# A change to a kernel

A Trainium2 kernel in raw Bass. Each change is traced through the code before it is run; then its result is given, and at the end why.

## The inputs

From the reference program:

~~~python
kernel_name = 'mk_decoder_preln_d2_seqx_r4_8b5846'
~~~

The reference program's inputs, by name, type and shape:

~~~text
x: float32 [16, 112, 256]
ctx_512: float32 [16, 375, 128]
L0_attn_W1_q: float32 [64, 256]
L0_attn_W2_q: float32 [64, 256]
L0_attn_W1_k: float32 [64, 256]
L0_attn_W2_k: float32 [64, 256]
L0_attn_W_v: float32 [256, 256]
L0_attn_b_v: float32 [256]
L0_attn_W_out: float32 [256, 256]
L0_attn_b_out: float32 [256]
L0_xattn_Wq: float32 [256, 256]
L0_xattn_bq: float32 [256]
L0_xattn_Wk: float32 [128, 256]
L0_xattn_bk: float32 [256]
L0_xattn_Wv: float32 [128, 256]
L0_xattn_bv: float32 [256]
L0_xattn_Wo: float32 [256, 256]
L0_xattn_bo: float32 [256]
L0_ffn_Wr: float32 [256, 8]
L0_ffn_br: float32 [8]
L0_ffn_W1: float32 [8, 256, 1024]
L0_ffn_b1: float32 [8, 1024]
L0_ffn_W2: float32 [8, 1024, 256]
L0_ffn_b2: float32 [8, 256]
L1_attn_Wq: float32 [256, 256]
L1_attn_Wk: float32 [256, 256]
L1_attn_Wv: float32 [256, 256]
L1_attn_Wg: float32 [256, 256]
L1_attn_Wo: float32 [256, 256]
L1_attn_lepe_w: float32 [256, 1, 5]
L1_attn_lepe_b: float32 [256]
L1_xattn_Wq: float32 [256, 256]
L1_xattn_Wkv: float32 [512, 128]
L1_xattn_Wo: float32 [256, 256]
L1_ffn_router_W: float32 [256, 8]
L1_ffn_router_b: float32 [8]
L1_ffn_W1: float32 [8, 256, 1024]
L1_ffn_b1: float32 [8, 1024]
L1_ffn_W2: float32 [8, 1024, 256]
L1_ffn_b2: float32 [8, 256]
~~~

## The kernel

This version passes the check below. Parts that the changes do not touch are left out, as marked.

~~~python
import math
from contextlib import ExitStack
import numpy as np
import concourse.bass as bass
from concourse import mybir
F32 = mybir.dt.float32
BF16 = mybir.dt.bfloat16
I32 = mybir.dt.int32
ALU = mybir.AluOpType
ACT = mybir.ActivationFunctionType
AX = mybir.AxisListType.X
NB, S, D = 16, 112, 256
# ... lines 13 to 16 left out
P = 128
NE, FF = 8, 1024
FJ = FF // P
LN_EPS = 1e-5
PLUCKER_SCALE = 6.0 ** -0.5
# ... lines 22 to 24 left out
MH, MD = 8, 32
TAPS = 5
SLOTS = 128
# ... lines 28 to 30 left out
QUADS = H // 4
# ... lines 32 to 37 left out
    def sb(self, name, shape, dt=F32):
        return self.ctx.enter_context(self.nc.sbuf_tensor(f"{self.name}_{name}", shape, dt))
    def ps(self, name, shape, dt=F32):
        return self.ctx.enter_context(self.nc.psum_tensor(f"{self.name}_ps_{name}", shape, dt))
    def sem(self, *names):
        made = [self.nc.alloc_semaphore(f"{self.name}_{n}") for n in names]
        self.sems += made
        return made if len(made) > 1 else made[0]
# ... lines 46 to 49 left out
def reused(eng, sem, n):
    if not isinstance(n, int) or n > 0:
        eng.wait_ge(sem, n)
# ... lines 53 to 67 left out
    def sb(name, shape, dt=F32):
        return ctx.enter_context(nc.sbuf_tensor(name, shape, dt))
    g = Kept()
    g.x = sb("x", [S, NB, D])
    g.mv = sb("mv", [S, NB, 2])
    g.rstd = sb("rstd", [S, NB])
    g.x_new = sb("x_new", [S, D])
    g.x_stats = sb("x_stats", [S, 6])
    g.x_mv = sb("x_mv", [S, 2])
    g.nhalf = sb("nhalf", [S, 2 * NB])
    g.ident = sb("ident", [P, P])
    g.ones = sb("ones", [P, P])
# ... lines 80 to 89 left out
    g.rows = sb("rows", [1, 2, D])
    g.bv = sb("bv", [P, 4])
    g.bvb = sb("bvb", [P, 4, S])
    g.w_l1 = sb("w_l1", [P, 2, 4, D])
    g.wo_l1 = sb("wo_l1", [P, 2, D])
    g.lepe = sb("lepe", [P, 2, TAPS + 1])
    g.rope = sb("rope", [S, 2, D])
# ... lines 97 to 103 left out
    MT, most = NT // SLOTS, expert_tiles(2)
# ... lines 105 to 110 left out
    g.before = sb("before", [S, S])
# ... lines 112 to 115 left out
def row_scales(pool, g, s_rstd):
    for n in range(4):
        rows = slice(4 * n, 4 * n + 4)
# ... lines 119 to 121 left out
def layer_norm(dve, g, out, b):
    return dve.tensor_scalar(out, g.x[:, bass.ds(b, 1), :], g.mv[:, bass.ds(b, 1), 0], g.rstd[:, bass.ds(b, 1)],
                             ALU.subtract, ALU.mult)
def add_to_x(dve, g, ps, b, s_x):
    xb = g.x[:, bass.ds(b, 1), :]
    new, stats, mv = g.x_new[:, :], g.x_stats[:, :], g.x_mv[:, :]
# ... lines 128 to 135 left out
def load_constants(sp, g, A):
    for n in range(4):
        rows = slice(4 * n, 4 * n + 4)
# ... lines 139 to 162 left out
def line_attention(nc, g, A):
    ph = Phase(nc, "line")
    C2 = 2 * H
    VB = 4
    xn = ph.sb("xn", [S, D])
    xT = ph.sb("xT", [P, 2, S])
# ... lines 169 to 173 left out
    sq = ph.sb("sq", [S, C2, 6])
    ss = ph.sb("ss", [S, 2, C2])
    inv = ph.sb("inv", [S, 2, C2])
# ... lines 177 to 182 left out
    mask = ph.sb("mask", [S, 4 * S], BF16)
    identb = ph.sb("identb", [S, S], BF16)
# ... lines 185 to 192 left out
    bs = ph.ps("s", [P, 4, 512])
    O = b_out[0:S, :].rearrange("q (h e) -> q h e", h=H)
    rstd, x_normed, x_turned, x_t, projected = ph.sem("rstd", "xnormed", "xturned", "x_t", "projected")
    points, v_copied, products, chain = ph.sem("points", "v_copied", "products", "chain")
    inv_done, q_ready, k_ready = ph.sem("inv", "q_ready", "k_ready")
    q_turned, k_turned, q_t, k_t = ph.sem("q_turned", "k_turned", "q_t", "k_t")
    scored, rooted, exped, valued, u_copied, u_turned = ph.sem("scored", "rooted", "exped", "valued", "u_copied", "u_turned")
    sums, normed, o_turned, o_t, out_made = ph.sem("sums", "normed", "o_turned", "o_t", "out_made")
    x_based, x_summed, x_stats = ph.sem("x_based", "x_summed", "x_stats")
    set_v, set_p, mask_set = ph.sem("set_v", "set_p", "mask_set")
    ident_set, half_set, x_read, x_known = ph.sem("ident_set", "half_set", "x_read", "x_known")
    spread, crow_made, crow_set = ph.sem("spread", "crow_made", "crow_set")
    def on(b):
        return 0 <= b < NB
    with nc.Block() as block:
# ... lines 208 to 211 left out
        def _(pe):
            def values(b):
                pe.wait_ge(exped, 2 * b + 2)
                reused(pe, u_copied, b)
                for c in range(4):
                    for j in range(4):
                        last = pe.matmul(b_val[32 * j:32 * j + HD + 1, c * S:(c + 1) * S], v[:, b % VB, 4 * c + j, :],
                                         e[:, j, c * S:(c + 1) * S], start=True, stop=True)
                last.then_inc(valued, 1)
# ... lines 221 to 244 stand in the diff
                                         lqT[32 * j:32 * j + 32, c, :], start=False, stop=True, skip_group_check=True)
# ... lines 246 to 252 stand in the diff
                last.then_inc(o_turned, 1)
            def out_product(b):
                pe.wait_ge(o_t, b + 1)
                for c in range(2):
                    last = pe.matmul(b_out[0:S, 0:D], aoT[:, c, :], g.wo_l0[:, c, :], start=(c == 0), stop=(c == 1))
                last.then_inc(out_made, 1)
            def project(b):
                pe.wait_ge(x_t, b + 1)
                reused(pe, v_copied, b)
                if b == 0:
                    pe.wait_ge(g.line_in, 16 * LINE_DMAS)
                for c in range(2):
                    last = pe.matmul(b_proj[0:S, :], xT[:, c, :], g.w_l0[:, c, :], start=(c == 0), stop=(c == 1))
                last.then_inc(projected, 1)
# ... lines 267 to 272 stand in the diff
            def constant_row():
                pe.wait_ge(spread, 1)
                for c in range(2):
# ... lines 276 to 302 stand in the diff
                act.wait_ge(valued, b + 1)
                reused(act, u_turned, b)
                act.activation(uT[:, :], b_val[:, 0:4 * S], ACT.Copy).then_inc(u_copied, 1)
            def x_copy(b):
                act.wait_ge(x_turned, b + 1)
                reused(act, projected, b)
                act.activation(xT[:, :, :].rearrange("p c t -> p (c t)"), b_turn[:, 0:2 * S], ACT.Copy).then_inc(x_t, 1)
            def q_copy(b):
                act.wait_ge(q_turned, b + 1)
                reused(act, scored, b)
                act.activation(lqT[:, :, :].rearrange("p c t -> p (c t)"), bs[:, 0, 0:4 * S], ACT.Copy).then_inc(q_t, 1)
            def ao_copy(b):
                act.wait_ge(o_turned, b + 1)
                reused(act, out_made, b)
                act.activation(aoT[:, :, :].rearrange("p c t -> p (c t)"), b_turn[:, 2 * S:4 * S], ACT.Copy).then_inc(o_t, 1)
            def exps(b):
                act.wait_ge(scored, b + 1)
                reused(act, valued, b)
                for i in range(2):
                    act.activation(e[:, 2 * i:2 * i + 2, :], bs[0:S, 2 * i:2 * i + 2, 0:4 * S], ACT.Exp,
                                   scale=PLUCKER_SCALE / 2).then_inc(rooted, 1)
                for i in range(2):
                    act.wait_ge(rooted, 2 * b + i + 1)
                    act.activation(e[:, 2 * i:2 * i + 2, :], e[:, 2 * i:2 * i + 2, :], ACT.Square).then_inc(exped, 1)
            def points_copy(b):
                act.wait_ge(projected, b + 1)
                reused(act, products, 4 * (b - 1))
                made = b_proj[0:S, 0:D].rearrange("t (r n i) -> t r n i", r=2, i=4)
                act.activation(pts[:, b % 2, :, :, 0:4], made, ACT.Copy)
                act.activation(pts[:, b % 2, :, :, 4:6], made[:, :, :, 1:3], ACT.Copy).then_inc(points, 1)
                reused(act, valued, b - VB + 1)
                act.activation(v[:, b % VB, :, 0:HD], b_proj[0:S, D:2 * D].rearrange("t (h e) -> t h e", h=H),
# ... lines 335 to 353 stand in the diff
                reused(dve, x_turned, b)
                dve.wait_ge(rstd, 2 * (b // 4) + 2)
                layer_norm(dve, g, xn[:, :], b).then_inc(x_normed, 1)
            def row_stats(n):
                dve.wait_ge(g.x_in[n], 16)
                for b in range(4 * n, 4 * n + 4):
                    dve.bn_stats(first_stats[:, b, :], g.x[:, b, :]).then_inc(x_read, 1)
                for b in range(4 * n, 4 * n + 4):
                    dve.wait_ge(x_read, b + 1)
                    dve.bn_aggr(g.mv[:, b, :], first_stats[:, b, :]).then_inc(x_known, 1)
            def exterior(b):
# ... lines 365 to 368 left out
                dve.tensor_tensor(m1[:, :, 0:3], p1[:, :, 0:1].to_broadcast(first), p2[:, :, 1:4], ALU.mult).then_inc(products, 1)
                dve.tensor_tensor(m1[:, :, 3:6], p1[:, :, 2:5], p2[:, :, 3:6], ALU.mult).then_inc(products, 1)
                dve.tensor_tensor(m2[:, :, 0:3], p2[:, :, 0:1].to_broadcast(first), p1[:, :, 1:4], ALU.mult).then_inc(products, 1)
                dve.tensor_tensor(m2[:, :, 3:6], p1[:, :, 3:6], p2[:, :, 2:5], ALU.mult).then_inc(products, 1)
# ... lines 373 to 393 left out
            def finish(b):
# ... lines 395 to 400 left out
                dve.bn_aggr(g.mv[:, b, :], stats[:, :]).then_inc(x_stats, 1)
            def normalise(b):
                dve.wait_ge(u_turned, b + 1)
                reused(dve, o_turned, b)
                dve.reciprocal(rs[:, :], O[:, :, HD]).then_inc(sums, 1)
                dve.wait_ge(sums, b + 1)
                dve.tensor_tensor(ao[:, :].rearrange("q (h e) -> q h e", h=H), O[:, :, 0:HD],
                                  rs[:, :].unsqueeze(2).to_broadcast([S, H, HD]), ALU.mult).then_inc(normed, 1)
            row_stats(0)
            dve.memset(v[:, :, :, HD:HD + 1].rearrange("t b h e -> t (b h) e"), 1.0).then_inc(set_v, 1)
            dve.memset(lq[:, :, :], 0.0).then_inc(set_v, 1)
            dve.memset(b_val[:, :], 0.0).then_inc(set_v, 1)
            normed_row(0)
            dve.wait_ge(ident_set, 3)
            dve.tensor_copy(identb[:, :], g.ident[0:S, 0:S]).then_inc(set_v, 1)
            dve.wait_ge(mask_set, 2)
            dve.tensor_copy(mask[:, :], maskf[:, :, :].rearrange("k c q -> k (c q)")).then_inc(set_v, 1)
            dve.wait_ge(g.line_in, 16 * LINE_DMAS)
# ... lines 419 to 442 stand in the diff
                rows = slice(4 * n, 4 * n + 4)
                pool.wait_ge(x_known, 4 * n + 4)
                pool.tensor_scalar(g.rstd[:, rows], g.mv[:, rows, 1], LN_EPS, None, ALU.add).then_inc(rstd, 1)
                pool.wait_ge(rstd, 2 * n + 1)
                pool.tensor_tensor(g.rstd[:, rows], g.rstd[:, rows], g.nhalf[:, 0:4], ALU.pow).then_inc(rstd, 1)
            pool.memset(g.ident[:, :], 0.0).then_inc(ident_set, 1)
            pool.memset(g.ones[:, :], 1.0).then_inc(ident_set, 1)
            pool.memset(g.nhalf[:, :], -0.5).then_inc(half_set, 1)
            pool.wait_ge(ident_set, 1)
            pool.affine_select(g.ident[:, :], g.ident[:, :], [[-1, P]], ALU.not_equal, 1.0, base=0,
                               channel_multiplier=1).then_inc(ident_set, 1)
            pool.wait_ge(half_set, 1)
            group_scales(0)
            pool.memset(maskf[:, :, :], 0.0).then_inc(mask_set, 1)
            pool.wait_ge(mask_set, 1)
# ... lines 458 to 467 stand in the diff
                pool.tensor_tensor(g.x[:, b, :], g.x[:, b, :], g.crow[:, 0, :], ALU.add).then_inc(x_based, 1)
# ... lines 469 to 474 stand in the diff
    PAIRS = H // 2
    RB, VB = 3, 2
    xn = ph.sb("xn", [S, D])
    xT = ph.sb("xT", [P, 2, S])
# ... lines 479 to 482 left out
    qT = ph.sb("qT", [P, RB, QUADS, S])
# ... lines 484 to 500 left out
    bo = ph.ps("o", [P, 512])
# ... lines 502 to 505 left out
    rstd, x_normed, x_turned, x_t, q_made, q_copied = ph.sem("rstd", "xnormed", "xturned", "x_t", "q_made", "q_copied")
    k_made, k_copied, v_made, v_copied = ph.sem("k_made", "k_copied", "v_made", "v_copied")
# ... lines 508 to 511 left out
    shifted, exped, valued, u_copied, u_turned = ph.sem("shifted", "exped", "valued", "u_copied", "u_turned")
    sums, normed, o_turned, o_t, out_made = ph.sem("sums", "normed", "o_turned", "o_t", "out_made")
    x_based, x_summed, x_stats = ph.sem("x_based", "x_summed", "x_stats")
# ... lines 515 to 517 left out
    set_v, ones_first, ones_set, zeros_set, qT_set, v_set, crow_set = ph.sem(
        "set_v", "ones_first", "ones_set", "zeros_set", "qT_set", "v_set", "crow_set")
    K_DMAS, Q_DMAS, NM_DMAS = 2, 3, 4
    def on(b):
        return 0 <= b < NB
# ... lines 523 to 526 left out
    with nc.Block() as block:
# ... lines 528 to 624 left out
            def x_turn(b):
                pe.wait_ge(x_normed, b + 1)
                reused(pe, nm_copied, b - 1)
                for c in range(2):
                    last = pe.transpose(bx[:, c * S:(c + 1) * S], xn[:, c * P:(c + 1) * P], g.ident[0:S, 0:S])
                last.then_inc(x_turned, 1)
# ... lines 631 to 672 left out
            def u_turn(b):
                pe.wait_ge(u_copied, b + 1)
                reused(pe, x_summed, b)
                for n in range(QUADS):
                    last = pe.transpose(bm[0:S, n * P:(n + 1) * P], uT[:, n * S:(n + 1) * S], g.ident[:, :])
                last.then_inc(u_turned, 1)
# ... lines 679 to 683 left out
            def out_product(b):
                pe.wait_ge(o_t, b + 1)
                for c in range(2):
                    last = pe.matmul(bm[0:S, 0:D], aoT[:, 1 - c, :], g.wo_x[:, layer, 1 - c, :], start=(c == 0), stop=(c == 1))
                last.then_inc(out_made, 1)
# ... lines 689 to 765 left out
            def exps(t, slot):
                act.wait_ge(shifted, PAIRS * t + slot + 1)
                reused(act, valued, 4 * t + slot // 2 - 1)
                act.activation(p[slot % 4][:, :, :], bp[0:CT, :, 0:NC3 * S], ACT.Exp).then_inc(exped, 1)
            def x_copy(b):
                act.wait_ge(x_turned, b + 1)
                reused(act, q_made, b)
                act.activation(xT[:, :, :].rearrange("p c t -> p (c t)"), bx[:, 0:2 * S], ACT.Copy).then_inc(x_t, 1)
# ... lines 774 to 838 left out
        def _(dve):
# ... lines 840 to 843 left out
            def normed_row(b):
                if b % 4 == 0:
                    dve.wait_ge(rstd, b // 2 + 2)
                reused(dve, x_turned, b)
                layer_norm(dve, g, xn[:, :], b).then_inc(x_normed, 1)
            def q_copy(b):
# ... lines 850 to 852 left out
                made = bx[:, 0:2 * S].rearrange("p (m t) -> p m t", m=2)
# ... lines 854 to 862 left out
            def normalise(b):
                dve.wait_ge(u_turned, b + 1)
                reused(dve, o_turned, b)
                dve.reciprocal(rs[:, :], O[:, :, HD]).then_inc(sums, 1)
                dve.wait_ge(sums, b + 1)
                dve.tensor_tensor(ao[:, :].rearrange("q (h e) -> q h e", h=H), O[:, :, 0:HD],
                                  rs[:, :].unsqueeze(2).to_broadcast([S, H, HD]), ALU.mult).then_inc(normed, 1)
            def finish(b):
# ... lines 871 to 926 left out
        def _(pool):
# ... lines 928 to 932 left out
            if layer == 0:
                pool.iota(g.em8[:, :, :], [[0, NB], [1, NE]], base=-NE, channel_multiplier=0, allow_small_or_imprecise_dtypes=True)
                for out, pattern, step in ((g.thr[:, :, :], [[0, NE], [SLOTS, NT // SLOTS]], 0), (g.tm[:, :], [[1, expert_tiles(2)]], 0),
                                           (g.part[:, :], [[0, 1]], 1), (g.place[:, :], [[1, SLOTS]], 0), (g.seq[:, :], [[1, NB]], 0)):
                    pool.iota(out, pattern, base=0, channel_multiplier=step, allow_small_or_imprecise_dtypes=True)
# ... lines 938 to 940 left out
                pool.affine_select(g.before[:, :], g.before[:, :], [[1, S]], ALU.is_gt, 0.0, base=0, channel_multiplier=-1)
                pool.wait_ge(crow_set, 1)
            for t in range(-3, NB + 2):
                if on(t - 2):
                    b = t - 2
                    pool.wait_ge(x_stats, 2 * b + 2)
                    pool.tensor_scalar(g.rstd[:, b:b + 1], g.mv[:, b, 1:2], LN_EPS, None, ALU.add).then_inc(x2_scaled, 1)
                    pool.wait_ge(x2_scaled, 2 * b + 1)
                    pool.tensor_tensor(g.rstd[:, b:b + 1], g.rstd[:, b:b + 1], g.nhalf[:, 0:1], ALU.pow).then_inc(x2_scaled, 1)
                if layer == 0 and on(t + 3):
                    pool.wait_ge(x_normed, t + 4)
                    pool.tensor_tensor(g.x[:, t + 3, :], g.x[:, t + 3, :], g.crow[:, 1, :], ALU.add).then_inc(x_based, 1)
    ph.close()
def linear_attention(nc, g):
# ... lines 955 to 1000 stand in the diff
            def queries_keys(b):
                pe.wait_ge(x_t, b + 1)
                reused(pe, roped, 3 * b)
                for c in range(2):
# ... lines 1005 to 1180 stand in the diff
            def row_stats(b):
                dve.wait_ge(x_summed, b + 1)
# ... lines 1183 to 1245 stand in the diff
        self.ph = ph = Phase(nc, f"ew{layer}")
        self.w = ph.sb("w", [P, NW, W_ROW])
        self.second = ph.sb("second", [P, 1])
        self.rows = ph.sb("rows", [P, 2], I32)
# ... lines 1250 to 1252 left out
def route(nc, g, layer, top, wrow, xrow_tile, trow, ew, w_dram):
    ph = Phase(nc, f"rt{layer}")
# ... lines 1255 to 1257 left out
    be = [S, NB, NE]
    eq, cand, oh1, oh2, lg2, rank, rowx, rowy, tmp, exps = [
        ph.sb(n, be) for n in ("eq", "cand", "oh1", "oh2", "lg2", "rank", "rowx", "rowy", "tmp", "exps")]
# ... lines 1261 to 1263 left out
    at = ph.sb("at", [S, 2, 2, NB], I32)
# ... lines 1265 to 1271 left out
    sums = [ph.sb(f"sums{u}", [P, NB // 2 + NB, NE]) for u in range(2)]
# ... lines 1273 to 1281 left out
    bt = ph.ps("t", [P, 512])
# ... lines 1283 to 1289 left out
    lg, em8, thr, tm, part, place, seq, before = g.lg, g.em8, g.thr, g.tm[:, 0:NTILE], g.part, g.place, g.seq, g.before
# ... lines 1291 to 1431 left out
    ph = Phase(nc, f"ex{layer}")
# ... lines 1433 to 1435 left out
    to = ph.sb("to", [P, NW, 1], I32)
    xg = ph.sb("xg", [P, NW, D])
    xT = ph.sb("xT", [P, 2, SLOTS])
    hT = ph.sb("hT", [P, 2, FJ, SLOTS])
    y = ph.sb("y", [P, 2, D])
    bt = ph.ps("t", [P, 512])
# ... lines 1442 to 1444 left out
    x_turned, x_t, h_made, h_act, h_dve, y_made, y_copied = ph.sem(
        "x_turned", "x_t", "h_made", "h_act", "h_dve", "y_made", "y_copied")
# ... lines 1447 to 1580 left out
    ph = Phase(nc, f"cb{layer}")
# ... lines 1582 to 1585 left out
    biased, scaled, x_based, rest, x_summed, x_stats, stored = ph.sem(
        "biased", "scaled", "x_based", "rest", "x_summed", "x_stats", "stored")
# ... lines 1588 to 1621 left out
            def row_stats(b):
                dve.wait_ge(x_summed, b + 1)
                reused(dve, x_stats, 2 * (b - 1))
                dve.bn_stats(stats[:, b % 2, :], g.x[:, b, :]).then_inc(x_stats, 1)
# ... lines 1626 to 1649 left out
def decoder(nc, A, out):
    xn_dram = [nc.dram_tensor(f"xn{l}", (NT, D), F32, kind="Internal").ap() for l in range(2)]
    y_dram = [nc.dram_tensor(f"ys{l}", ((1 + (2 - l) * NB) * S + expert_tiles(2 - l) * SLOTS, D), F32, kind="Internal").ap() for l in range(2)]
# ... lines 1653 to 1669 left out
    inv = 10000.0 ** (-np.arange(0, MD, 2) / MD)
# ... lines 1671 to 1713 left out
~~~

## The check

Each version is built for the chip and then run in the instruction-level simulator with its race detector on. The run must end, and the outputs must be finite and agree with the reference within bounds. A version can fail by a data race, a semaphore race, a deadlock, NaN or inf, wrong values, a read of memory that it has not written, or a refusal by the build. The simulator fills memory that was never written with NaN and refuses most reads of bytes that still belong to an earlier tile.

## Change 1, to the kernel above

~~~diff
--- before.py
+++ after.py
@@ -221,24 +221,27 @@
             def x_turn(b):
                 pe.wait_ge(x_normed, b + 1)
                 reused(pe, x_t, b)
-                reused(pe, o_t, b - 4)
+                reused(pe, o_t, b - 5)
                 for c in range(2):
                     last = pe.transpose(b_turn[:, c * S:(c + 1) * S], xn[:, c * P:(c + 1) * P], g.ident[0:S, 0:S])
                 last.then_inc(x_turned, 1)
             def lines_turn(b):
-                reused(pe, exped, 2 * b)
+                reused(pe, rooted, 2 * b)
                 for n, (lines, ready, turned) in enumerate(((lq, q_ready, q_turned), (lk, k_ready, k_turned))):
                     pe.wait_ge(ready, b + 1)
                     for c in range(4):
                         last = pe.transpose(bs[:, n, c * S:(c + 1) * S],
                                             lines[:, 4 * c:4 * c + 4, :].rearrange("t h e -> t (h e)"), g.ident[0:S, 0:S])
                     last.then_inc(turned, 1)
+            def masks(b, low):
+                if low:
+                    pe.wait_ge(q_t, b + 1)
+                    pe.wait_ge(k_t, b + 1)
+                else:
+                    reused(pe, rooted, 2 * b)
+                for j in ((0, 1) if low else (2, 3)):
+                    pe.matmul(bs[0:S, j, 0:4 * S], identb[:, :], mask[:, :], start=True, stop=True)
             def scores(b):
-                for j in (2, 3, 0, 1):
-                    if j == 0:
-                        pe.wait_ge(q_t, b + 1)
-                        pe.wait_ge(k_t, b + 1)
-                    pe.matmul(bs[0:S, j, 0:4 * S], identb[:, :], mask[:, :], start=True, stop=True)
                 for c in range(4):
                     for j in range(4):
                         last = pe.matmul(bs[0:S, j, c * S:(c + 1) * S], lkT[32 * j:32 * j + 32, c, :],
@@ -246,7 +249,7 @@
                 last.then_inc(scored, 1)
             def ao_turn(b):
                 pe.wait_ge(normed, b + 1)
-                pe.wait_ge(x_t, min(b + 5, NB))
+                pe.wait_ge(x_t, min(b + 6, NB))
                 reused(pe, o_t, b)
                 for c in range(2):
                     last = pe.transpose(b_turn[:, (2 + c) * S:(3 + c) * S], ao[:, c * P:(c + 1) * P], g.ident[0:S, 0:S])
@@ -267,6 +270,8 @@
             def u_turn(b):
                 pe.wait_ge(u_copied, b + 1)
                 reused(pe, x_summed, b)
+                if b == 0:
+                    pe.wait_ge(crow_set, 1)
                 for n in range(4):
                     last = pe.transpose(b_out[0:S, n * P:(n + 1) * P], uT[:, n * S:(n + 1) * S], g.ident[:, :])
                 last.then_inc(u_turned, 1)
@@ -276,27 +281,30 @@
                     pe.matmul(b_out[0:S, 0:D], g.bvb[:, c, :], g.wo_l0[:, c, :], start=(c == 0), stop=False)
                 pe.matmul(b_out[0:S, 0:D], g.ones[0:1, 0:S], g.rows[0:1, 0, :], start=False, stop=True).then_inc(crow_made, 1)
             pe.wait_ge(ident_set, 3)
-            for t in range(NB + 5):
-                if on(t - 3):
-                    values(t - 3)
-                if on(t):
-                    x_turn(t)
-                if on(t - 2):
-                    lines_turn(t - 2)
-                if on(t - 4):
-                    ao_turn(t - 4)
-                if on(t - 2):
-                    scores(t - 2)
-                if on(t - 4):
-                    out_product(t - 4)
+            x_turn(0)
+            for t in range(NB + 4):
                 if on(t):
                     project(t)
+                if on(t + 1):
+                    x_turn(t + 1)
                 if t == 0:
                     constant_row()
                     pe.wait_ge(set_v, 5)
                     pe.wait_ge(set_p, 2)
+                if on(t - 4):
+                    u_turn(t - 4)
+                if on(t - 2):
+                    lines_turn(t - 2)
+                    masks(t - 2, False)
                 if on(t - 3):
-                    u_turn(t - 3)
+                    values(t - 3)
+                if on(t - 4):
+                    ao_turn(t - 4)
+                if on(t - 2):
+                    masks(t - 2, True)
+                    scores(t - 2)
+                if on(t - 4):
+                    out_product(t - 4)
         @block.scalar
         def _(act):
             def u_copy(b):
@@ -335,19 +343,20 @@
                                ACT.Copy).then_inc(v_copied, 1)
             act.wait_ge(ident_set, 2)
             act.activation(warm[:, :], g.ones[0:S, 0:1], ACT.Exp)
-            for t in range(NB + 5):
+            x_copy(0)
+            for t in range(NB + 4):
+                if on(t - 3):
+                    exps(t - 3)
+                if on(t + 1):
+                    x_copy(t + 1)
+                if on(t - 2):
+                    q_copy(t - 2)
+                if on(t):
+                    points_copy(t)
                 if on(t - 3):
                     u_copy(t - 3)
-                if on(t):
-                    x_copy(t)
-                if on(t - 2):
-                    q_copy(t - 2)
                 if on(t - 4):
                     ao_copy(t - 4)
-                if on(t - 2):
-                    exps(t - 2)
-                if on(t):
-                    points_copy(t)
         @block.vector
         def _(dve):
             def normed_row(b):
@@ -419,24 +428,25 @@
             dve.tensor_copy(g.bvb[:, :, :], g.bv[:, :].unsqueeze(2).to_broadcast([P, 4, S])).then_inc(spread, 1)
             dve.wait_ge(set_v, 5)
             dve.wait_ge(set_p, 2)
+            normed_row(1)
             for t in range(NB + 5):
-                if t < 3:
-                    row_stats(t + 1)
-                if t == 1:
+                if t == 0:
                     dve.wait_ge(crow_made, 1)
                     dve.tensor_copy(g.crow[:, 0, :], b_out[0:S, 0:D]).then_inc(crow_set, 1)
-                if on(t - 1):
-                    exterior(t - 1)
+                if on(t - 5):
+                    finish(t - 5)
+                if on(t - 4):
+                    normalise(t - 4)
                 if on(t - 2):
                     k_copy(t - 2)
-                if on(t + 1):
-                    normed_row(t + 1)
-                if on(t - 4):
-                    finish(t - 4)
+                if on(t + 2):
+                    normed_row(t + 2)
+                if on(t):
+                    exterior(t)
                 if on(t - 1):
                     unit_lines(t - 1)
-                if on(t - 3):
-                    normalise(t - 3)
+                if t % 4 == 0 and t < 12:
+                    row_stats(t // 4 + 1)
         @block.gpsimd
         def _(pool):
             def group_scales(n):
@@ -458,10 +468,7 @@
             pool.affine_select(maskf[:, :, :], maskf[:, :, :], [[0, 4], [1, S]], ALU.is_ge, MASKED, base=0,
                                channel_multiplier=-1).then_inc(mask_set, 1)
             pool.memset(lk[:, :, :], 0.0).then_inc(set_p, 2)
-            for t in range(1, NB + 1):
-                b = t - 1
-                if t < 4:
-                    group_scales(t)
+            for b in range(NB):
                 if b == 0:
                     pool.wait_ge(crow_set, 1)
                 pool.wait_ge(x_normed, b + 1)
@@ -469,6 +476,8 @@
                 pool.wait_ge(chain, 4 * b + 4)
                 reused(pool, k_ready, b - 1)
                 pool.tensor_tensor(inv[:, b % 2], ss[:, b % 2], g.nhalf[:, :], ALU.pow).then_inc(inv_done, 1)
+                if b % 4 == 0 and b < 12:
+                    group_scales(b // 4 + 1)
     ph.close()
 def cross_attention(nc, g, layer, xn_dram):
     ph = Phase(nc, f"xa{layer}")
@@ -955,46 +964,54 @@
     ph = Phase(nc, "lin")
     PAD = TAPS // 2
     HM = MH // 2
-    VW = P + 2 * HM
+    VW = P + 2
+    SIDE = [n for n in range(TAPS) if n != PAD]
     xn = ph.sb("xn", [S, 2, D])
     xT = ph.sb("xT", [P, 2, S])
     t1 = ph.sb("t1", [S, 2 * D])
     t2 = ph.sb("t2", [S, 2 * D])
     qk = ph.sb("qk", [S, 2, 2 * D])
-    v = ph.sb("v", [S, 2, 2, VW])
-    gate = ph.sb("gate", [S, 3, D])
+    v = ph.sb("v", [S, 2, 2, P + 1])
+    vT = ph.sb("vT", [P, 2, 2, S])
+    gate = ph.sb("gate", [P, 3, 2, S])
+    conv = ph.sb("conv", [P, 2, 2, S])
     qT = ph.sb("qT", [P, 2, S])
-    vT = ph.sb("vT", [P, 2, S + 2 * PAD])
-    kv = ph.sb("kv", [P, 2, VW])
-    mask = ph.sb("mask", [P, 2, VW])
-    taps = ph.sb("taps", [P, 2, TAPS + 1, P])
-    lift = ph.sb("lift", [S, D])
+    kd = ph.sb("kd", [P, 2, HM])
+    kv = ph.sb("kv", [P, 2, P])
+    mask = ph.sb("mask", [P, P])
+    sums = ph.sb("sums", [P, 2, 2])
+    shift = ph.sb("shift", [S, NB])
+    den = ph.sb("den", [S, 2, HM])
     inv = ph.sb("inv", [S, 2, HM])
-    o1 = ph.sb("o1", [S, D])
-    o2 = ph.sb("o2", [S, D])
-    o3 = ph.sb("o3", [S, D])
-    og = ph.sb("og", [S, D])
+    wide = ph.sb("wide", [S, 2, HM, MD])
+    numv = ph.sb("numv", [P, 2, S])
+    o1 = ph.sb("o1", [P, 2, S])
+    o2 = ph.sb("o2", [P, 2, S])
     oT = ph.sb("oT", [P, 2, S])
     stats = ph.sb("stats", [S, 6])
-    ba, bqk, bvg, bkv, bt, bnd, bc, bo = [ph.ps(n, [P, 512]) for n in ("a", "qk", "vg", "kv", "t", "nd", "c", "o")]
+    ba, bqk, bv, bvg, bkv, bt, bnd, bo = [ph.ps(n, [P, 512]) for n in ("a", "qk", "v", "vg", "kv", "t", "nd", "o")]
     rstd, x_normed, x_turned, x_t, qk_made, roped, qk_done = ph.sem(
         "rstd", "xnormed", "xturned", "x_t", "qk_made", "roped", "qk_done")
-    vg_made, v_copied, g_copied, v_turned, vT_copied = ph.sem("vg_made", "v_copied", "g_copied", "v_turned", "vT_copied")
-    kv_made, kv_masked, q_turned, q_t, num_made = ph.sem("kv_made", "kv_masked", "q_turned", "q_t", "num_made")
-    conv_made, inverted, divided, lifted, conv_added = ph.sem("conv_made", "inverted", "divided", "lifted", "conv_added")
-    gated, o_turned, o_t, out_made, x_summed, x_stats = ph.sem("gated", "o_turned", "o_t", "out_made", "x_summed", "x_stats")
-    set_v, set_p, mask_set, taps_set, lift_made, lift_set = ph.sem("set_v", "set_p", "mask_set", "taps_set", "lift_made", "lift_set")
+    v_made, v_copied, vg_made, vT_copied, conv_based, g_copied = ph.sem(
+        "v_made", "v_copied", "vg_made", "vT_copied", "conv_based", "g_copied")
+    kv_made, kv_masked, sums_copied, q_turned, q_t, num_made = ph.sem(
+        "kv_made", "kv_masked", "sums_copied", "q_turned", "q_t", "num_made")
+    conv_sum, widened, num_copied, den_added, inverted, spread, divided, conv_added, gated = ph.sem(
+        "conv_sum", "widened", "num_copied", "den_added", "inverted", "spread", "divided", "conv_added", "gated")
+    out_made, x_summed, x_stats = ph.sem("out_made", "x_summed", "x_stats")
+    set_v, set_p, mask_set, shifts = ph.sem("set_v", "set_p", "mask_set", "shifts")
     def on(b):
         return 0 <= b < NB
     def flat(ap):
         return ap.rearrange("p c t -> p (c t)")
-    num = bnd[0:S, 0:2 * VW].rearrange("t (m n) -> t m n", m=2)
+    DEN, INV = 2 * VW, 2 * S
+    made = bkv[:, 0:2 * VW].rearrange("p (m n) -> p m n", m=2)
     with nc.Block() as block:
         @block.tensor
         def _(pe):
             def x_turn(b):
                 pe.wait_ge(x_normed, b + 1)
-                reused(pe, o_t, b - 2)
+                reused(pe, x_t, b)
                 for c in range(2):
                     last = pe.transpose(ba[:, c * S:(c + 1) * S], xn[:, b % 2, :].rearrange("t (p c) -> t c p", c=2)[:, c, :], g.ident[0:S, 0:S])
                 last.then_inc(x_turned, 1)
@@ -1005,176 +1022,200 @@
                     last = pe.matmul(bqk[0:S, :], xT[:, 1 - c, :], g.w_l1[:, 1 - c, 0:2, :].rearrange("p r n -> p (r n)"),
                                      start=(c == 0), stop=(c == 1))
                 last.then_inc(qk_made, 1)
-            def values_gates(b):
+            def values(b):
                 reused(pe, v_copied, b)
+                for c in range(2):
+                    last = pe.matmul(bv[0:S, 0:D], xT[:, c, :], g.w_l1[:, c, 2, :], start=(c == 0), stop=(c == 1))
+                last.then_inc(v_made, 1)
+            def turned_values_gates(b):
+                reused(pe, conv_based, b)
                 reused(pe, g_copied, b)
-                for c in range(2):
-                    last = pe.matmul(bvg[0:S, :], xT[:, c, :], g.w_l1[:, c, 2:4, :].rearrange("p r n -> p (r n)"),
-                                     start=(c == 0), stop=(c == 1))
+                for r in range(2):
+                    for m in range(2):
+                        for c in range(2):
+                            last = pe.matmul(bvg[:, (2 * r + m) * S:(2 * r + m + 1) * S], g.w_l1[:, c, 2 + r, m * P:(m + 1) * P],
+                                             xT[:, c, :], start=(c == 0), stop=(c == 1))
                 last.then_inc(vg_made, 1)
             def keys_values(b):
                 pe.wait_ge(qk_done, b + 1)
                 pe.wait_ge(v_copied, b + 1)
                 if b == 0:
-                    pe.wait_ge(set_v, 2)
+                    pe.wait_ge(set_v, 1)
                 reused(pe, kv_masked, b)
+                reused(pe, sums_copied, b)
+                reused(pe, den_added, b)
                 for m in range(2):
-                    last = pe.matmul(bkv[:, m * VW:(m + 1) * VW], qk[:, b % 2, D + m * P:D + (m + 1) * P], v[:, b % 2, m, :],
+                    pe.matmul(bkv[:, m * VW:m * VW + P + 1], qk[:, b % 2, D + m * P:D + (m + 1) * P], v[:, b % 2, m, :],
+                              start=True, stop=True)
+                for m in range(2):
+                    last = pe.matmul(bkv[:, m * VW + P + 1:m * VW + P + 2], v[:, b % 2, m, 0:P], g.ones[0:S, 0:1],
                                      start=True, stop=True)
                 last.then_inc(kv_made, 1)
             def q_turn(b):
-                pe.wait_ge(vT_copied, b + 1)
+                reused(pe, q_t, b)
                 for m in range(2):
                     last = pe.transpose(bt[:, m * S:(m + 1) * S], qk[:, b % 2, m * P:(m + 1) * P], g.ident[0:S, 0:S])
                 last.then_inc(q_turned, 1)
-            def v_turn(b):
-                pe.wait_ge(v_copied, b + 1)
-                reused(pe, q_t, b)
-                for m in range(2):
-                    last = pe.transpose(bt[:, (2 + m) * S:(3 + m) * S], v[:, b % 2, m, 0:P], g.ident[0:S, 0:S])
-                last.then_inc(v_turned, 1)
-            def convolution(b):
-                pe.wait_ge(vT_copied, b + 1)
-                reused(pe, conv_added, b)
-                for m in range(2):
-                    for n in range(TAPS):
-                        last = pe.matmul(bc[0:S, m * P:(m + 1) * P], vT[:, m, n:n + S], taps[:, m, n, :],
-                                         start=(n == 0), stop=(n == TAPS - 1))
-                last.then_inc(conv_made, 1)
             def numerators(b):
+                pe.wait_ge(q_t, b + 1)
                 pe.wait_ge(kv_masked, b + 1)
-                pe.wait_ge(q_t, b + 1)
                 reused(pe, divided, b)
                 for m in range(2):
-                    pe.matmul(bnd[0:S, m * VW:(m + 1) * VW], qT[:, m, :], kv[:, m, :], start=True, stop=True)
-                    last = pe.matmul(bnd[0:S, m * VW:m * VW + P], g.ones[0:S, 0:S], v[:, b % 2, m, 0:P], start=False, stop=True,
-                                     skip_group_check=True)
+                    pe.matmul(bkv[0:S, DEN + m * HM:DEN + (m + 1) * HM], qT[:, m, :], kd[:, m, :], start=True, stop=True)
+                for m in range(2):
+                    last = pe.matmul(bnd[:, m * S:(m + 1) * S], kv[:, m, :], qT[:, m, :], start=True, stop=True)
                 last.then_inc(num_made, 1)
-            def o_turn(b):
+            def inverse_spread(b):
+                pe.wait_ge(widened, b + 1)
+                pe.wait_ge(num_copied, b + 1)
+                for m in range(2):
+                    last = pe.transpose(bnd[:, INV + m * S:INV + (m + 1) * S],
+                                        wide[:, m].rearrange("t h e -> t (h e)"), g.ident[0:S, 0:S])
+                last.then_inc(spread, 1)
+            def out_product(b):
                 pe.wait_ge(gated, b + 1)
-                pe.wait_ge(x_t, min(b + 3, NB))
-                for c in range(2):
-                    last = pe.transpose(ba[:, (2 + c) * S:(3 + c) * S], og[:, c * P:(c + 1) * P], g.ident[0:S, 0:S])
-                last.then_inc(o_turned, 1)
-            def out_product(b):
-                pe.wait_ge(o_t, b + 1)
                 reused(pe, x_summed, b)
                 for c in range(2):
                     last = pe.matmul(bo[0:S, 0:D], oT[:, c, :], g.wo_l1[:, c, :], start=(c == 0), stop=(c == 1))
                 last.then_inc(out_made, 1)
-            pe.wait_ge(taps_set, 2 * (TAPS + 1))
-            for m in range(2):
-                last = pe.matmul(bo[0:S, m * P:(m + 1) * P], g.ones[:, 0:S], taps[:, m, TAPS, :], start=True, stop=True)
-            last.then_inc(lift_made, 1)
             x_turn(0)
             for t in range(NB + 2):
                 if on(t):
                     queries_keys(t)
+                if on(t - 2):
+                    inverse_spread(t - 2)
                 if on(t - 1):
                     keys_values(t - 1)
                     q_turn(t - 1)
                 if on(t):
-                    values_gates(t)
-                if on(t - 2):
-                    o_turn(t - 2)
-                if on(t - 1):
-                    convolution(t - 1)
-                    numerators(t - 1)
+                    values(t)
+                    turned_values_gates(t)
                 if on(t + 1):
                     x_turn(t + 1)
-                if on(t):
-                    v_turn(t)
                 if on(t - 2):
-                    if t == 2:
-                        pe.wait_ge(lift_set, 1)
                     out_product(t - 2)
+                if on(t - 1):
+                    numerators(t - 1)
         @block.scalar
         def _(act):
+            def normed_row(b):
+                if b % 4 == 0:
+                    act.wait_ge(shifts, b // 2 + 2)
+                reused(act, x_turned, b - 1)
+                act.activation(xn[:, b % 2, :], g.x[:, b, :], ACT.Identity, scale=g.rstd[:, b:b + 1],
+                               bias=shift[:, b:b + 1]).then_inc(x_normed, 1)
             def x_copy(b):
                 act.wait_ge(x_turned, b + 1)
                 reused(act, vg_made, b)
                 act.activation(flat(xT[:, :, :]), ba[:, 0:2 * S], ACT.Copy).then_inc(x_t, 1)
+            def sums_copy(b):
+                act.wait_ge(kv_made, b + 1)
+                reused(act, divided, b - 1)
+                act.activation(sums[:, b % 2, :], made[:, :, P + 1], ACT.Copy).then_inc(sums_copied, 1)
             def q_copy(b):
                 act.wait_ge(q_turned, b + 1)
                 reused(act, num_made, b)
                 act.activation(flat(qT[:, :, :]), bt[:, 0:2 * S], ACT.Copy).then_inc(q_t, 1)
             def v_copy(b):
+                act.wait_ge(v_made, b + 1)
+                reused(act, kv_made, b - 1)
+                act.activation(v[:, b % 2, :, 0:P], bv[0:S, 0:D].rearrange("t (m e) -> t m e", m=2), ACT.Copy).then_inc(v_copied, 1)
+            def vT_copy(b):
                 act.wait_ge(vg_made, b + 1)
-                reused(act, num_made, b - 1)
-                act.activation(v[:, b % 2, :, 0:P], bvg[0:S, 0:D].rearrange("t (m e) -> t m e", m=2), ACT.Copy).then_inc(v_copied, 1)
+                reused(act, conv_sum, 8 * (b - 1))
+                act.activation(flat(vT[:, b % 2]), bvg[:, 0:2 * S], ACT.Copy).then_inc(vT_copied, 1)
+                reused(act, conv_added, b - 1)
+                for m in range(2):
+                    last = act.activation(conv[:, b % 2, m, :], bvg[:, m * S:(m + 1) * S], ACT.Identity,
+                                          scale=g.lepe[:, m, PAD:PAD + 1], bias=g.lepe[:, m, TAPS:TAPS + 1])
+                last.then_inc(conv_based, 1)
             def g_copy(b):
                 reused(act, gated, b - 2)
-                act.activation(gate[:, b % 3, :], bvg[0:S, D:2 * D], ACT.Copy).then_inc(g_copied, 1)
-            def vT_copy(b):
-                act.wait_ge(v_turned, b + 1)
-                reused(act, conv_made, b)
-                if b == 0:
-                    act.wait_ge(set_v, 2)
-                act.activation(vT[:, :, PAD:PAD + S], bt[:, 2 * S:4 * S].rearrange("p (m t) -> p m t", m=2), ACT.Copy) \
-                    .then_inc(vT_copied, 1)
-            def o_copy(b):
-                act.wait_ge(o_turned, b + 1)
-                reused(act, out_made, b)
-                act.activation(flat(oT[:, :, :]), ba[:, 2 * S:4 * S], ACT.Copy).then_inc(o_t, 1)
+                act.activation(flat(gate[:, b % 3]), bvg[:, 2 * S:4 * S], ACT.Copy).then_inc(g_copied, 1)
+            def num_copy(b):
+                act.wait_ge(num_made, b + 1)
+                reused(act, divided, b)
+                for m in range(2):
+                    last = act.activation(numv[:, m, :], bnd[:, m * S:(m + 1) * S], ACT.Identity, bias=sums[:, b % 2, m:m + 1])
+                last.then_inc(num_copied, 1)
+            def widen(b):
+                act.wait_ge(inverted, b + 1)
+                reused(act, spread, b)
+                act.activation(wide[:, :, :, :], inv[:, :, :].unsqueeze(3).to_broadcast([S, 2, HM, MD]), ACT.Copy).then_inc(widened, 1)
+            normed_row(0)
+            normed_row(1)
             x_copy(0)
             for t in range(NB + 2):
+                if on(t - 2):
+                    num_copy(t - 2)
+                    widen(t - 2)
                 if on(t - 1):
+                    sums_copy(t - 1)
                     q_copy(t - 1)
                 if on(t):
                     v_copy(t)
+                    vT_copy(t)
                     g_copy(t)
-                if on(t - 2):
-                    o_copy(t - 2)
                 if on(t + 1):
                     x_copy(t + 1)
-                if on(t):
-                    vT_copy(t)
+                if on(t + 2):
+                    normed_row(t + 2)
         @block.vector
         def _(dve):
             def halves(ap):
                 return ap.rearrange("t (h r e) -> t h r e", r=2, e=MD // 2)
-            def wide(ap, r):
+            def spanned(ap, r):
                 return ap[:, r * MD // 2:(r + 1) * MD // 2].unsqueeze(1).to_broadcast([S, 2 * MH, MD // 2])
-            def normed_row(b):
-                if b % 4 == 0:
-                    dve.wait_ge(rstd, b // 2 + 2)
-                reused(dve, x_turned, b - 1)
-                layer_norm(dve, g, xn[:, b % 2, :], b).then_inc(x_normed, 1)
             def rope(b):
                 dve.wait_ge(qk_made, b + 1)
                 reused(dve, qk_done, b)
                 dve.tensor_tensor(t1[:, :].rearrange("t (h e) -> t h e", e=MD), bqk[0:S, :].rearrange("t (h e) -> t h e", e=MD),
                                   g.rope[:, 0, 0:MD].unsqueeze(1).to_broadcast([S, 2 * MH, MD]), ALU.mult).then_inc(roped, 1)
                 for r in range(2):
-                    dve.tensor_tensor(halves(t2[:, :])[:, :, r], halves(bqk[0:S, :])[:, :, 1 - r], wide(g.rope[:, 1, :], r),
+                    dve.tensor_tensor(halves(t2[:, :])[:, :, r], halves(bqk[0:S, :])[:, :, 1 - r], spanned(g.rope[:, 1, :], r),
                                       ALU.mult).then_inc(roped, 1)
+                dve.wait_ge(roped, 3 * (b + 1))
+                reused(dve, q_turned, b - 1)
+                dve.tensor_tensor(qk[:, b % 2, :], t1[:, :], t2[:, :], ALU.add).then_inc(qk_done, 1)
             def mask_kv(b):
-                dve.wait_ge(kv_made, b + 1)
+                dve.wait_ge(sums_copied, b + 1)
                 reused(dve, num_made, b)
                 if b == 0:
-                    dve.wait_ge(set_p, 3)
-                dve.tensor_tensor(flat(kv[:, :, :]), bkv[:, 0:2 * VW], flat(mask[:, :, :]), ALU.mult).then_inc(kv_masked, 1)
+                    dve.wait_ge(set_p, 1)
+                dve.tensor_tensor(kd[:, :, :], made[:, :, P:P + 1].to_broadcast([P, 2, HM]),
+                                  mask[:, 0:P:MD].unsqueeze(1).to_broadcast([P, 2, HM]), ALU.mult)
+                dve.tensor_tensor(kv[:, :, :], made[:, :, 0:P], mask[:, :].unsqueeze(1).to_broadcast([P, 2, P]),
+                                  ALU.mult).then_inc(kv_masked, 1)
+            def side_taps(b):
+                dve.wait_ge(vT_copied, b + 1)
+                dve.wait_ge(conv_based, b + 1)
+                for i, n in enumerate(SIDE):
+                    d = n - PAD
+                    lo, hi = max(0, -d), min(S, S - d)
+                    if i:
+                        dve.wait_ge(conv_sum, 8 * b + 2 * i)
+                    for m in range(2):
+                        dve.scalar_tensor_tensor(conv[:, b % 2, m, lo:hi], vT[:, b % 2, m, lo + d:hi + d], g.lepe[:, m, n:n + 1],
+                                                 conv[:, b % 2, m, lo:hi], ALU.mult, ALU.add).then_inc(conv_sum, 1)
+            def invert(b):
+                dve.wait_ge(num_made, b + 1)
+                dve.tensor_scalar(den[:, :, :], bkv[0:S, DEN:DEN + 2 * HM].rearrange("t (m h) -> t m h", m=2), float(S), None,
+                                  ALU.add).then_inc(den_added, 1)
+                dve.wait_ge(den_added, b + 1)
+                reused(dve, widened, b)
+                dve.reciprocal(inv[:, :, :], den[:, :, :]).then_inc(inverted, 1)
             def divide(b):
-                dve.wait_ge(num_made, b + 1)
-                dve.tensor_scalar(inv[:, :, :], num[:, :, P:P + HM], float(S), None, ALU.add).then_inc(inverted, 1)
-                dve.wait_ge(inverted, 3 * b + 1)
-                dve.tensor_tensor(inv[:, :, :], inv[:, :, :], num[:, :, P + HM:VW], ALU.add).then_inc(inverted, 1)
-                dve.wait_ge(inverted, 3 * b + 2)
-                dve.reciprocal(inv[:, :, :], inv[:, :, :]).then_inc(inverted, 1)
-                dve.wait_ge(inverted, 3 * b + 3)
-                reused(dve, lifted, b)
-                dve.tensor_tensor(o1[:, :].rearrange("t (m h e) -> t m h e", m=2, h=HM),
-                                  num[:, :, 0:P].rearrange("t m (h e) -> t m h e", h=HM),
-                                  inv[:, :, :].unsqueeze(3).to_broadcast([S, 2, HM, MD]), ALU.mult).then_inc(divided, 1)
-            def add_conv(b):
-                dve.wait_ge(lifted, b + 1)
-                dve.wait_ge(conv_made, b + 1)
-                dve.tensor_tensor(o3[:, :], o2[:, :], bc[0:S, 0:D], ALU.add).then_inc(conv_added, 1)
+                dve.wait_ge(spread, b + 1)
+                dve.wait_ge(num_copied, b + 1)
+                dve.tensor_tensor(flat(o1[:, :, :]), flat(numv[:, :, :]), bnd[:, INV:INV + 2 * S], ALU.mult).then_inc(divided, 1)
             def gate_row(b):
+                dve.wait_ge(divided, b + 1)
+                dve.wait_ge(conv_sum, 8 * (b + 1))
+                dve.tensor_tensor(flat(o2[:, :, :]), flat(o1[:, :, :]), flat(conv[:, b % 2]), ALU.add).then_inc(conv_added, 1)
                 dve.wait_ge(conv_added, b + 1)
                 dve.wait_ge(g_copied, b + 1)
-                reused(dve, o_turned, b)
-                dve.tensor_tensor(og[:, :], o3[:, :], gate[:, b % 3, :], ALU.mult).then_inc(gated, 1)
+                reused(dve, out_made, b)
+                dve.tensor_tensor(flat(oT[:, :, :]), flat(o2[:, :, :]), flat(gate[:, b % 3]), ALU.mult).then_inc(gated, 1)
             def add_out(b):
                 dve.wait_ge(out_made, b + 1)
                 dve.tensor_tensor(g.x[:, b, :], g.x[:, b, :], bo[0:S, 0:D], ALU.add).then_inc(x_summed, 1)
@@ -1183,63 +1224,39 @@
                 dve.bn_stats(stats[:, :], g.x[:, b, :]).then_inc(x_stats, 1)
                 dve.wait_ge(x_stats, 2 * b + 1)
                 dve.bn_aggr(g.mv[:, b, :], stats[:, :]).then_inc(x_stats, 1)
-            for m in range(2):
-                for n in range(TAPS + 1):
-                    dve.tensor_scalar(taps[:, m, n, :], g.ident[:, :], g.lepe[:, m, n:n + 1], None, ALU.mult).then_inc(taps_set, 1)
-            normed_row(0)
-            dve.memset(v[:, :, :, P:VW].rearrange("t u m e -> t (u m) e"), 1.0).then_inc(set_v, 1)
-            dve.memset(vT[:, :, 0:PAD], 0.0)
-            dve.memset(vT[:, :, PAD + S:2 * PAD + S], 0.0).then_inc(set_v, 1)
-            dve.wait_ge(lift_made, 1)
-            dve.tensor_copy(lift[:, :], bo[0:S, 0:D]).then_inc(lift_set, 1)
+            dve.memset(v[:, :, :, P:P + 1].rearrange("t u m e -> t (u m) e"), 1.0).then_inc(set_v, 1)
             for t in range(NB + 3):
                 if on(t - 2):
-                    divide(t - 2)
+                    invert(t - 2)
                 if on(t - 3):
                     add_out(t - 3)
                 if on(t):
                     rope(t)
+                if on(t - 1):
+                    mask_kv(t - 1)
                 if on(t - 2):
-                    add_conv(t - 2)
+                    divide(t - 2)
                     gate_row(t - 2)
                 if on(t - 1):
-                    mask_kv(t - 1)
-                if on(t + 1):
-                    normed_row(t + 1)
+                    side_taps(t - 1)
                 if on(t - 3):
                     row_stats(t - 3)
         @block.gpsimd
         def _(pool):
-            def rope_sum(b):
-                pool.wait_ge(roped, 3 * (b + 1))
-                reused(pool, q_turned, b - 1)
-                pool.tensor_tensor(qk[:, b % 2, :], t1[:, :], t2[:, :], ALU.add).then_inc(qk_done, 1)
-            def lift_row(b):
-                pool.wait_ge(divided, b + 1)
-                if b == 0:
-                    pool.wait_ge(lift_set, 1)
-                reused(pool, conv_added, b)
-                pool.tensor_tensor(o2[:, :], o1[:, :], lift[:, :], ALU.add).then_inc(lifted, 1)
             row_scales(pool, g, rstd)
-            pool.memset(mask[:, :, :], MD ** -0.5).then_inc(mask_set, 1)
-            sq = mask[:, :, 0:P].rearrange("p m (h e) -> p m h e", e=MD)
-            low, high = mask[:, :, P:P + HM], mask[:, :, P + HM:VW]
+            for n in range(4):
+                rows = slice(4 * n, 4 * n + 4)
+                pool.wait_ge(rstd, 2 * n + 2)
+                pool.tensor_tensor(shift[:, rows], g.mv[:, rows, 0], g.rstd[:, rows], ALU.mult).then_inc(shifts, 1)
+                pool.wait_ge(shifts, 2 * n + 1)
+                pool.tensor_scalar(shift[:, rows], shift[:, rows], -1.0, None, ALU.mult).then_inc(shifts, 1)
+            pool.memset(mask[:, :], MD ** -0.5).then_inc(mask_set, 1)
+            sq = mask[:, :].rearrange("p (h e) -> p h e", e=MD)
             pool.wait_ge(mask_set, 1)
-            pool.affine_select(sq, sq, [[0, 2], [-MD, HM], [0, MD]], ALU.is_ge, 0.0, base=0, channel_multiplier=1).then_inc(mask_set, 1)
-            pool.affine_select(low, low, [[0, 2], [-MD, HM]], ALU.is_ge, 0.0, base=0, channel_multiplier=1).then_inc(mask_set, 1)
-            pool.affine_select(high, high, [[0, 2], [-MD, HM]], ALU.is_ge, 0.0, base=-(24), channel_multiplier=1).then_inc(mask_set, 1)
-            pool.wait_ge(mask_set, 4)
-            pool.affine_select(sq, sq, [[0, 2], [MD, HM], [0, MD]], ALU.is_ge, 0.0, base=MD - 1,
+            pool.affine_select(sq, sq, [[-MD, HM], [0, MD]], ALU.is_ge, 0.0, base=0, channel_multiplier=1).then_inc(mask_set, 1)
+            pool.wait_ge(mask_set, 2)
+            pool.affine_select(sq, sq, [[MD, HM], [0, MD]], ALU.is_ge, 0.0, base=MD - 1,
                                channel_multiplier=-1).then_inc(set_p, 1)
-            pool.affine_select(low, low, [[0, 2], [MD, HM]], ALU.is_ge, 0.0, base=24 - 1,
-                               channel_multiplier=-1).then_inc(set_p, 1)
-            pool.affine_select(high, high, [[0, 2], [MD, HM]], ALU.is_ge, 0.0, base=MD - 1,
-                               channel_multiplier=-1).then_inc(set_p, 1)
-            for t in range(NB + 2):
-                if on(t - 2):
-                    lift_row(t - 2)
-                if on(t):
-                    rope_sum(t)
     ph.close()
 class ExpertWeights:
     def __init__(self, nc, layer):
~~~

### Trace

1. The hunks, in order.
   - Line attention, PE: `x_turn` waits `o_t` at b-5, not b-4. `lines_turn` waits `rooted`, not `exped`. `masks` is split out of `scores`. `ao_turn` waits `x_t` at `min(b + 6, NB)`. `u_turn(0)` gains `crow_set`. The loop is reordered, with `x_turn` one trip ahead. Banks b_turn, bs, b_out.
   - Line attention, ACT, DVE and Pool: loops reordered; `finish` and `normalise` one trip later; `exterior` one trip earlier; `row_stats` at t = 0, 4, 8; `group_scales` after `inv_done`.
   - Linear attention: turned layout. VW = 130, new vT, conv, kd, sums, shift, den, wide and numv, bank bv in place of bc, new semaphores, every engine loop rewritten, masks shrunk, LayerNorm moved to ACT.

2. b_turn holds x columns 0:2S and ao columns 2S:4S in one bank. On PE trip t, the turn before `x_turn(t+1)` is `ao_turn(t-5)` of trip t-1. `reused(pe, o_t, b - 5)` with b = t+1 asks o_t ≥ t-4, so `ao_copy(t-5)` has ended. `ao_turn(t-4)` asks x_t ≥ t+2, so `x_copy(t+1)` has ended. At t = 19, b = 15, min(21, 16) = 16, which is reachable. Neither copy can read while PE writes the bank.

3. Does `rooted` free bs early? The first pair of activations in `exps` reads bs; the Square pair reads only e. rooted ≥ 2b means both reads for b-1 ended, so `lines_turn(b)` (banks 0, 1) and `masks(b, False)` (banks 2, 3) may write. `masks(b, True)` waits q_t and k_t at b+1, after the readers of banks 0 and 1. `scores` accumulates over the masks with start=False; only `values` in b_val and `ao_turn` in b_turn come between, so no start clears bits in bs.

4. b_out: `constant_row` at t = 0, the DVE copy into crow, then `u_turn(0)` at t = 4 behind `crow_set`. Later `u_turn(t-4)` asks x_summed ≥ t-4, which is `finish(t-5)`, DVE's first item in trip t, itself needing `out_product(t-5)` from PE trip t-1. `out_product` follows o_t, hence `normed`, hence the reads of O. This bank is ordered.

5. Deadlock in line attention, first trips: `x_turn(0)` needs `normed_row(0)`; `x_copy(0)` precedes the ACT loop; `normed_row(1)` needs x_turned ≥ 1 only, and stands before DVE waits for `crow_made`. PE's `x_turn(1)` thus ends before `constant_row`, with no ring. Scales: `normed_row(4)` at DVE t = 2 needs rstd 4, from `group_scales(1)` after Pool's b = 0, whose chain count of 4 comes from the work of row 0 by DVE t = 1, and whose x_known 8 comes from `row_stats(1)` at t = 0. `normed_row(8)` at t = 6 needs `row_stats(2)` at t = 4 and Pool's b = 4 (DVE t ≤ 5). `normed_row(12)` at t = 10 likewise uses t = 8 and b = 8.

6. Middle trip t of that phase: ACT `exps(t-3)` needs scored t-2 from PE trip t-1; `lines_turn(t-2)` needs it and `unit_lines(t-2)` from DVE trip t-1; `values(t-3)` needs exped; `u_copy(t-3)` needs valued and u_turned t-3, given earlier in the same PE trip. v's four slots: `points_copy(t)` asks valued ≥ t-3, the last reader of that slot. Last trips: PE and ACT reach t = 19 with row 15, DVE reaches t = 20 for `finish(15)`.

7. Does `exterior(t)` before `unit_lines(t-1)` overwrite what the latter reads? Printed: `ss[:, b % 2]`, `inv[:, b % 2]`, pts by b % 2 with products ≥ 4(b-1). Most of the remaining line buffers and of the interior of both functions is left out. The three named carry two slots, which is what the skew needs; nothing printed shows a single slot read across it.

8. Linear attention, ACT `normed_row`: x·rstd + shift, shift = -mean·rstd. Pool counts: n = 0 gives 2, n = 3 gives 8; ACT waits b//2 + 2 = 2, 4, 6, 8. xn has two slots with x_turned ≥ b-1. `row_stats` rewrites g.mv[:, b] only after a chain that began with `shifts` for that group.

9. bkv: columns 0:129 and 130:259 for kv with the key sum at 128, columns 129 and 259 for the v sums, 260:268 for DEN; 268 ≤ 512. Each matmul is a single start/stop, so cleared bits harm nothing. Order for b: PE kv_made; ACT `sums_copy`; DVE `mask_kv` (waits `sums_copied`); PE DEN (waits `kv_masked`); DVE `invert`; PE `keys_values(b+1)` (waits `den_added`). ACT and DVE never read the bank together.

10. bnd: numerators in 0:224, inverses in 224:448. `inverse_spread` waits `num_copied`; `divide` waits `spread`; `numerators(b+1)` waits `divided`. kd's write carries no increment, but `kv_masked` sits on the next DVE instruction; the Trainium skill calls VectorE's queue strict FIFO. bvg holds 448 columns, four closed groups, read by ACT alone and freed by `conv_based` and `g_copied`. bv, bt, ba and bo each have one reader and a reuse wait. Eight banks are named, as before.

11. Values: DEN is q·(ksum × mask[:, 0:P:32]), the mask holding MD**-0.5 on the head blocks after selects p-32h ≥ 0 and 32h+31-p ≥ 0; plus S. Numerator is kv^T·q plus the unscaled v sum as bias. That is the old formula without the 24/8 split. Taps: old vT[n + t] with pad 2 is v[t+n-2]; the new d = n-2, with lo = 2, hi = 112 at n = 0 and lo = 0, hi = 110 at n = 4, agrees. The centre tap and the bias come from the ACT base.

12. Reuse: conv_sum is 8 per row, waits at 8b+2, +4, +6 within a row, 8(b+1) in `gate_row`, and 8(b-1) before vT[b%2] is rewritten. conv[b%2] waits conv_added ≥ b-1. qk[b%2] waits q_turned ≥ b-1, which follows `keys_values` on PE. v[b%2] waits kv_made ≥ b-1; its ones column is behind `set_v`. ACT now reads g.lepe; the old DVE likewise read it at phase start with no wait, and its load wait is not printed.

13. Deadlock, trip t: `invert(t-2)` needs num_made t-1 from PE trip t-1; `widen`, then `inverse_spread`, then `keys_values(t-1)`, `sums_copy`, `mask_kv`, `divide`, `gate_row`, `out_product`, `numerators(t-1)` form a chain, each item reachable in the four queues. ACT `vT_copy(t)` asks conv_added ≥ t-1, which is `gate_row(t-2)` in DVE trip t, needing `mask_kv(t-1)`, whose `sums_copy(t-1)` stands earlier on ACT, and `rope(t)`, whose `queries_keys(t)` opens PE's trip. No ring forms; t = 0 and t = 18 only drop items.

14. Operands: GpSimd touches SBUF only; DVE takes at most one PSUM input; Identity takes [P, 1] scale and bias. SBUF use falls with taps gone.

15. No printed line yields a fault. The riskiest access is the bkv sharing among three engines, closed by `dve.wait_ge(sums_copied, b + 1)` and `reused(pe, den_added, b)`; the left-out buffers of `exterior` keep some doubt. The forecast is a pass.

Verdict before the run: it passes the check (chance of passing: 80 in 100).

### Result

The version passed the check.

## Why change 1 passed

A near version was refused by the build:

~~~text
AssertionError: scalar_tensor_tensor: in0 and in1 cannot both be in PSUM; an instruction reads at most one non-scalar input from PSUM (copy one to SBUF first)
  line 1667, in decoder: line_attention(nc, g, A) if layer == 0 else linear_attention(nc, g)
  line 1153, in linear_attention: @block.vector
  line 1231, in _: divide(t - 2)
  line 1201, in divide: last = dve.scalar_tensor_tensor(o1[:, m, :], bnd[:, m * S:(m + 1) * S], sums[:, b % 2, m:m + 1],
~~~

From that version to this one (the hunks that bear on the fault; 4 others are left out):

~~~diff
--- before.py
+++ after.py
@@ -985,4 +985,5 @@
     inv = ph.sb("inv", [S, 2, HM])
     wide = ph.sb("wide", [S, 2, HM, MD])
+    numv = ph.sb("numv", [P, 2, S])
     o1 = ph.sb("o1", [P, 2, S])
     o2 = ph.sb("o2", [P, 2, S])
@@ -996,6 +997,6 @@
     kv_made, kv_masked, sums_copied, q_turned, q_t, num_made = ph.sem(
         "kv_made", "kv_masked", "sums_copied", "q_turned", "q_t", "num_made")
-    conv_sum, widened, den_added, inverted, spread, divided, conv_added, gated = ph.sem(
-        "conv_sum", "widened", "den_added", "inverted", "spread", "divided", "conv_added", "gated")
+    conv_sum, widened, num_copied, den_added, inverted, spread, divided, conv_added, gated = ph.sem(
+        "conv_sum", "widened", "num_copied", "den_added", "inverted", "spread", "divided", "conv_added", "gated")
     out_made, x_summed, x_stats = ph.sem("out_made", "x_summed", "x_stats")
     set_v, set_p, mask_set, shifts = ph.sem("set_v", "set_p", "mask_set", "shifts")
@@ -1066,4 +1068,5 @@
             def inverse_spread(b):
                 pe.wait_ge(widened, b + 1)
+                pe.wait_ge(num_copied, b + 1)
                 for m in range(2):
                     last = pe.transpose(bnd[:, INV + m * S:INV + (m + 1) * S],
@@ -1130,4 +1133,10 @@
                 reused(act, gated, b - 2)
                 act.activation(flat(gate[:, b % 3]), bvg[:, 2 * S:4 * S], ACT.Copy).then_inc(g_copied, 1)
+            def num_copy(b):
+                act.wait_ge(num_made, b + 1)
+                reused(act, divided, b)
+                for m in range(2):
+                    last = act.activation(numv[:, m, :], bnd[:, m * S:(m + 1) * S], ACT.Identity, bias=sums[:, b % 2, m:m + 1])
+                last.then_inc(num_copied, 1)
             def widen(b):
                 act.wait_ge(inverted, b + 1)
@@ -1139,4 +1148,5 @@
             for t in range(NB + 2):
                 if on(t - 2):
+                    num_copy(t - 2)
                     widen(t - 2)
                 if on(t - 1):
@@ -1197,9 +1207,6 @@
             def divide(b):
                 dve.wait_ge(spread, b + 1)
-                dve.wait_ge(sums_copied, b + 1)
-                for m in range(2):
-                    last = dve.scalar_tensor_tensor(o1[:, m, :], bnd[:, m * S:(m + 1) * S], sums[:, b % 2, m:m + 1],
-                                                    bnd[:, INV + m * S:INV + (m + 1) * S], ALU.add, ALU.mult)
-                last.then_inc(divided, 1)
+                dve.wait_ge(num_copied, b + 1)
+                dve.tensor_tensor(flat(o1[:, :, :]), flat(numv[:, :, :]), bnd[:, INV:INV + 2 * S], ALU.mult).then_inc(divided, 1)
             def gate_row(b):
                 dve.wait_ge(divided, b + 1)
~~~

The place that could most easily break is `divide`. It needs the numerators plus the value sums, multiplied by the spread inverses, and PE leaves both numerators and inverses in `bnd`, which is PSUM.

The near version gave both to one instruction: `bnd[:, m * S:(m + 1) * S]` as in0 and `bnd[:, INV + m * S:INV + (m + 1) * S]` as in1 of `scalar_tensor_tensor`. The builder refused it: "in0 and in1 cannot both be in PSUM". That rule comes from the message. The Trainium skill's PSUM page gives the same limit of one PSUM tensor input per VectorE instruction, and says that the chip reads a second one as zeros without an error.

Here `num_copy` has ScalarE move the numerators to SBUF `numv`, adding `sums[:, b % 2, m:m + 1]` as bias. `divide` multiplies `flat(numv[:, :, :])` by `bnd[:, INV:INV + 2 * S]`, so only one input is PSUM.

The copy adds a ScalarE reader of `bnd`. `pe.wait_ge(num_copied, b + 1)` in `inverse_spread` keeps PE's transposes out of that bank until the read ends, and `reused(pe, divided, b)` holds back the next numerators. The refusal shows only the operand fault; removing these waits is not run.

The trace in hindsight. The forecast was right. Step 14 holds the deciding rule, "DVE takes at most one PSUM input", though it does not name `divide`'s operands. Step 10 closes the order on `bnd` through `num_copied`, `spread` and `divided`. One word of step 5 is too strong: `normed_row(1)` does not need x_turned "only", since it also waits `rstd` at 2, but `normed_row(0)` has already met that wait and the conclusion stands. Recounted: 260:268 for DEN, 224:448 for the inverses, 8 `conv_sum` increments a row, and SBUF lower by 1472 fp32 per partition in the linear phase.

Step 7 leaned on left-out buffers, steps 5 and 6 on left-out increments in `exterior` and `unit_lines`, step 8 on the left-out body of `row_scales`, and step 12 on an unprinted load wait for `g.lepe`. The pass settles those doubts for the simulated run only.

To carry over. When a VectorE instruction combines two matmul or transpose results, check that at most one tensor input is PSUM. If one is first copied to SBUF by ScalarE, check that PE waits for that copy before it writes the same bank again.
